# A change to a kernel

A Trainium2 kernel in raw Bass. Each change is traced through the code before it is run; then its result is given, and at the end why.

## The inputs

From the reference program:

~~~python
kernel_name = 'mk_cond_resid_d4_seqx_r4_1ca3c1'
~~~

The reference program's inputs, by name, type and shape:

~~~text
x: float32 [32, 64, 1024]
itok_B_0_15: int32 [32]
itok_B_2_6: int32 [32]
itok_B_78_3631: int32 [32]
itok_B_0_31: int32 [32]
L0_cond_weights: float32 [16, 64, 64]
L1_cond_W_gate: float32 [2752, 1024]
L1_cond_W_up: float32 [2752, 1024]
L1_cond_W_down: float32 [1024, 2752]
L1_cond_A_gate: float32 [1, 16, 16, 1024]
L1_cond_B_gate: float32 [1, 16, 2752, 16]
L1_cond_A_up: float32 [1, 16, 16, 1024]
L1_cond_B_up: float32 [1, 16, 2752, 16]
L1_cond_A_down: float32 [1, 16, 16, 2752]
L1_cond_B_down: float32 [1, 16, 1024, 16]
L2_cond_log_dt: float32 [64]
L2_cond_C: float32 [64, 64, 2]
L2_cond_log_A_real: float32 [64, 64]
L2_cond_A_imag: float32 [64, 64]
L2_cond_D: float32 [64]
L3_cond_weights: float32 [32, 64, 64]
L3_cond_biases: float32 [32, 1, 64]
~~~

## The kernel

This version passes the check below. Parts that the changes do not touch are left out, as marked.

~~~python
from contextlib import ExitStack
import concourse.bass as bass
import numpy as np
from concourse import mybir
ALU = mybir.AluOpType
ACT = mybir.ActivationFunctionType
F32 = mybir.dt.float32
F32R = mybir.dt.float32r
I32 = mybir.dt.int32
P = 128
B, C, T = 32, 64, 1024
F, RANK = 2752, 16
NCOND, NLORA, NSUBJ = 16, 16, 32
NST = 64
NCH = 4
CB = B // NCH
TOK = CB * C
KB = T // P
PAIRS = B // 2
CP = CB // 2
FULL = F // P
# ... lines 22 to 39 stand in the diff
def build(nc, x, cond, lora, length, subj, w0, wgu, wd, agu, ad, bgu, bd, log_dt, c_ri, log_ar, a_im,
          d_skip, w3, bias, out):
    ctx = ExitStack()
    with ctx:
        def sem(name):
            return ctx.enter_context(nc.semaphore(name))
        def dram(name, shape):
# ... lines 47 to 54 stand in the diff
        def place(at, items):
            tiles = []
            for name, shape, dt in items:
                tiles.append(nc.alloc_sbuf_tensor_at(name, shape, dt, offset=at))
# ... lines 59 to 77 stand in the diff
        (ex_x, ex_k, ex_r, ex_p, ex_t, ex_i), at = place(at, [
            (n, [P, 2, C], I32 if n == "ex_i" else F32) for n in "ex_x ex_k ex_r ex_p ex_t ex_i".split()])
        s |= {"dt_": ex_x[:, 0, :], "ea": ex_x[:, 1, :]}
        (jj, ph, drow, last, dexp, vv, ve, uu, ue, ux, rr, ksb, kzero), _ = place(at, [
            ("jj", [P, LS], F32), ("ph", [P, 1], F32), ("drow", [1, C], F32),
            ("last", [1, LS], F32), ("dexp", [1, C, LS], F32),
# ... lines 84 to 93 stand in the diff
        par_in = sem("par_in")
        consts = sem("consts")
        w0_in = sem("w0_in")
        w0_ready = sem("w0_ready")
# ... lines 98 to 103 stand in the diff
        l0_lo = sem("l0_lo")
        raw_in = [sem(f"raw_in{i}") for i in range(2)]
        hi_done = [sem(f"hi_done{i}") for i in range(2)]
        lo_done = [sem(f"lo_done{i}") for i in range(2)]
        unit_done = [sem(f"unit_done{i}") for i in range(2)]
        t_step = sem("t_step")
        t_ready = sem("t_ready")
        silu_done = sem("silu_done")
        mul_done = sem("mul_done")
        act_hi_done = sem("act_hi_done")
        act_done = sem("act_done")
# ... lines 115 to 121 stand in the diff
        x1_in = sem("x1_in")
        toep_in = [sem(f"toep_in{i}") for i in range(TRING)]
        ug_ready = sem("ug_ready")
# ... lines 125 to 133 left out
        CREDIT_CONV, CREDIT_Y, CREDIT_X1 = TRING, 2, 2
# ... lines 135 to 137 left out
        xr = x.rearrange("(c q p) t -> c p q t", c=NCH, q=CP)
        outr = out.rearrange("(n p) t -> n p t", p=P)
        def split_views(u):
# ... lines 141 to 157 stand in the diff
                for q in range(CP):
                    if not (isinstance(c, int) and c == 0):
                        sp.wait_ge(l0_done, (c - 1) * CP + q + 1)
                    sp.dma_start(xn[:, q, :], xr[c, :, q, :]).then_inc(x_in[q], 16)
            def load_unit(c, u, parts):
                i = u % 2
                sp.wait_ge(lo_done[i], nth(c, u))
                for dst, src in parts:
                    sp.dma_start(dst, src).then_inc(raw_in[i], 16)
# ... lines 167 to 173 stand in the diff
                                      agu_of[c, :, u * n + g * n // 2:u * n + (g + 1) * n // 2])
                                     for g in range(2)])
                with sp.Fori(0, FULL) as f:
# ... lines 177 to 187 stand in the diff
                    dst = flat(u % 2, 0, CB * w).rearrange("p (b w) -> p b w", w=w)
                    load_unit(c, u, [(dst[:, b:b + CB // 2, :],
                                      ad_of[c, :, b:b + CB // 2, k0 * RANK:k1 * RANK])
# ... lines 191 to 221 stand in the diff
            for i in range(2):
                sp.wait_ge(out_stored[i], 16 * PAIRS // 2)
        @block.gpsimd
        def _(pool):
            pool.dma_start(ids[0:1, 0, :], cond).then_inc(ids_in, 16)
            pool.dma_start(ids[0:1, 1, :], lora).then_inc(ids_in, 16)
            pool.dma_start(ids[0:1, 2, :], subj).then_inc(ids_in, 16)
            made = [0]
            def const(ins):
                ins.then_inc(consts, 1)
                made[0] += 1
                pool.wait_ge(consts, made[0])
            def select(tile, op, fill, base, pattern, m):
                const(pool.affine_select(out=tile, in_=tile, compare_op=op, fill=fill, base=base,
                                         pattern=pattern, channel_multiplier=m))
# ... lines 237 to 240 left out
            const(pool.memset(last[:, :], 0.0))
            const(pool.memset(last[0:1, LS - 1:LS], 1.0))
            const(pool.memset(dexp[:, :, :], 0.0))
# ... lines 244 to 289 stand in the diff
                    pool.wait_ge(conv_done, g * URING + (j + 1 - URING + CREDIT_CONV))
                    pool.tensor_copy(ug[:, j, :, :].rearrange("p l (c b) -> p l c b", c=NCH),
                                     x1h[:, :, :, :, g * URING + j]).then_inc(ug_ready, 1)
        @block.scalar
        def _(act):
            def load(dst, src):
                act.dma_start(dst, src).then_inc(par_in, 16)
# ... lines 297 to 299 left out
            for g in range(2):
                rows = slice(64 * g, 64 * g + 64)
# ... lines 302 to 321 left out
            act.dma_start(k_dram[:, T:KROW], kzero[:, :]).then_inc(k_stored, 16)
            act.dma_start(k_dram[:, 0:T].rearrange("h (a j) -> a h j", j=LS), ksb[:, :, :]).then_inc(k_stored, 16)
            def hi(c, u):
                i = u % 2
# ... lines 326 to 335 stand in the diff
                for q in range(CP):
                    act.wait_ge(l0_done, c * CP + q + 1)
                    b = L0B + 2 * (q % 2)
                    act.activation(xhi[:, :, q * P:(q + 1) * P],
                                   ps[:, b:b + 2, :].rearrange("p b (k m) -> p (b k) m", m=P),
                                   ACT.Copy).then_inc(l0_hi, 1)
                with act.Fori(0, FULL) as f:
# ... lines 343 to 349 stand in the diff
                    act.activation(silu[:, :], ps[:, GATE, :], ACT.Silu).then_inc(silu_done, 1)
                u = 2 + GU - 1
                hi(c, u)
                hi(c, u + 1)
                act.wait_ge(unit_done[0], nth(c, u) + 1)
                act.wait_ge(mul_done, c * FB + FULL + 1)
                act.activation(silu[0:REST, :], ps[0:REST, GATE, :], ACT.Silu).then_inc(silu_done, 1)
# ... lines 357 to 362 stand in the diff
                hi(c, U_DOWN + 1)
                with act.Fori(0, KB // 2 - 1) as h:
                    for par in range(2):
                        for i in range(2):
# ... lines 367 to 379 stand in the diff
                    act.wait_ge(conv_done, g * TRING + (j + 1))
                    act.activation(toep[:, j, :], rtoep[:, j, ::-1], ACT.Copy).then_inc(toep_ready, 1)
            for n in range(PAIRS):
# ... lines 383 to 386 left out
                act.activation(x2n[:, n % 2, :], ps[:, b:b + 2, :].rearrange("p a t -> p (a t)"),
                               ACT.Copy).then_inc(x2n_ready, 1)
        @block.tensor
        def _(pe):
            def products(bank, w, nblk, r_hi, r_lo, start, stop, first=0):
                for k in range(first, first + nblk):
                    for n, (wt, r) in enumerate(((whi, r_hi), (whi, r_lo), (wlo, r_hi))):
                        ins = pe.matmul(bank, wt[:, w, k, :], r(k), start=start and k == first and n == 0,
                                        stop=stop and k == first + nblk - 1 and n == 2)
                return ins
            pe.wait_ge(kg, KG_UV)
            per_bank = 512 // LS
            for h in range(C):
# ... lines 400 to 403 left out
                ins = pe.matmul(ps[0:LS, h // per_bank, hb * LS:(hb + 1) * LS], uu[:, h, :], vv[:, h, :],
                                start=False, stop=hb == per_bank - 1)
            ins.then_inc(kg, 1)
            pe.wait_ge(w0_ready, 1)
            with pe.Fori(0, NCH) as c:
                pe.wait_ge(x1_ready, c * KB + CREDIT_X1)
                for q in range(CP):
                    pe.wait_ge(x_in[q], c * 16 + 16)
                    if q >= 2:
                        pe.wait_ge(l0_lo, c * CP + q - 1)
                    b = L0B + 2 * (q % 2)
# ... lines 415 to 421 stand in the diff
                    pe.wait_ge(l0_lo, c * CP + 2 * u + 2)
                    pe.wait_ge(lo_done[u], nth(c, u) + 1)
                    t0 = u * TOK // 2
                    products(ps[:, DOWN + u, 0:TOK // 2], u, KB, lambda k: xhi[:, k, t0:t0 + TOK // 2],
                             lambda k: xlo[:, k, t0:t0 + TOK // 2], True, True).then_inc(unit_done[u], 1)
                def x_hi(k):
# ... lines 428 to 436 stand in the diff
                    pe.wait_ge(lo_done[0], nth(c, 2) + f + 1)
                    products(ps[:, GATE, :], 0, KB, x_hi, x_lo, True, False)
                    pe.wait_ge(t_ready, c * 5 + 5)
                    lora_b(ps[:, GATE, :], 0, KB, 0).then_inc(unit_done[0], 1)
                    pe.wait_ge(mul_done, c * FB + f + 1)
                    pe.wait_ge(lo_done[1], nth(c, 2) + f + 1)
                    products(ps[:, UP, :], 1, KB, x_hi, x_lo, True, False)
                    lora_b(ps[:, UP, :], 1, KB, 1).then_inc(unit_done[1], 1)
                u = 2 + GU - 1
# ... lines 446 to 477 stand in the diff
                    pe.wait_ge(toep_ready, h + (1 + TRING))
                    pe.wait_ge(ug_ready, h + 1)
# ... lines 480 to 482 left out
                    for d in range(KB):
                        ins = pe.matmul(y[:, d * B:], toep[:, j, d * P:(d + 1) * P], u[:, 0:(KB - d) * B],
                                        start=d == 0, stop=d == KB - 1)
                    ins.then_inc(conv_done, 1)
            pe.wait_ge(x2_done, C + CREDIT_Y)
            pe.wait_ge(w3_ready, 1)
            def turn(n):
                if n >= 2:
                    pe.wait_ge(x2n_ready, n - 1)
                for k in range(KB):
                    ins = pe.transpose(ps[:, 2 * (n % 2) + k // 4, (k % 4) * P:(k % 4) * P + P],
                                       x1s[:, n // CP, k, (n % CP) * P:(n % CP) * P + P], ident[:, :])
                ins.then_inc(turned, 1)
            turn(0)
            for n in range(PAIRS):
                if n + 1 < PAIRS:
                    turn(n + 1)
                pe.wait_ge(x2n_ready, n + 1)
# ... lines 501 to 507 stand in the diff
        def _(dve):
            for i in range(2):
                dve.sem_inc(lo_done[i], 1)
                dve.sem_inc(unit_done[i], 1)
                dve.sem_inc(x1_stored[i], 16)
            dve.sem_inc(silu_done, 1)
            dve.sem_inc(mul_done, 1)
            dve.sem_inc(act_done, 1)
            dve.sem_inc(t_ready, 1)
            dve.sem_inc(x2_done, CREDIT_Y)
            dve.sem_inc(x1_ready, CREDIT_X1)
            dve.sem_inc(conv_done, CREDIT_CONV)
            dve.sem_inc(toep_ready, TRING)
# ... lines 521 to 643 left out
            after()
            did(tt(uu[:, :, :], uu[:, :, :], ux[:, :, :], ALU.add))
# ... lines 646 to 707 stand in the diff
                    dve.wait_ge(l0_hi, c * CP + q + 1)
                    b = L0B + 2 * (q % 2)
                    sl = slice(q * P, (q + 1) * P)
# ... lines 711 to 730 stand in the diff
                            gate_up(c, f - 1, full, ps[:, UP, :])
                u = 2 + GU - 1
                lo(c, u)
                dve.wait_ge(unit_done[1], nth(c, u - 1) + 1)
                gate_up(c, FULL - 1, full, ps[:, UP, :])
                lo(c, u + 1)
                lo(c, u + 2)
                gate_up(c, FULL, slice(0, REST), ps[REST:P, GATE, :])
# ... lines 739 to 768 stand in the diff
                    h = g * 2 + j
                    dve.wait_ge(conv_done, h + (1 + CREDIT_CONV))
# ... lines 771 to 775 left out
                    tt(xh, xh, yv[:, j, :, :].rearrange("p l (c b) -> p l c b", c=NCH),
                       ALU.add).then_inc(x2_done, 1)
            for n in range(PAIRS):
# ... lines 779 to 781 left out
                ts(ostage[:, n % 2, :], ps[:, 4 + 2 * (n % 2):6 + 2 * (n % 2), :].rearrange("p a t -> p (a t)"),
                   bcol[:, n:n + 1], None, ALU.add).then_inc(out_ready, 1)
def blocks(a, n):
    return a.reshape(n, P, -1).transpose(1, 0, 2)
def kernel(x, itok_B_0_15, itok_B_2_6, itok_B_78_3631, itok_B_0_31, L0_cond_weights, L1_cond_W_gate,
# ... lines 787 to 792 left out
    cut = FULL * P
# ... lines 794 to 798 left out
    wgu = w.reshape(KB, P, GU, P).transpose(2, 1, 0, 3)
    bg = n(L1_cond_B_gate)[0].transpose(0, 2, 1).reshape(NLORA * RANK, F)
# ... lines 801 to 815 stand in the diff
        "w0": n(L0_cond_weights), "wgu": wgu, "wd": wd, "agu": agu, "ad": ad, "bgu": bgu, "bd": bd,
        "log_dt": n(L2_cond_log_dt), "c_ri": n(L2_cond_C).transpose(2, 1, 0), "log_ar": n(L2_cond_log_A_real).T,
# ... lines 818 to 828 left out
~~~

## The check

Each version is built for the chip and then run in the instruction-level simulator with its race detector on. The run must end, and the outputs must be finite and agree with the reference within bounds. A version can fail by a data race, a semaphore race, a deadlock, NaN or inf, wrong values, a read of memory that it has not written, or a refusal by the build. The simulator fills memory that was never written with NaN and refuses most reads of bytes that still belong to an earlier tile.

## Change 1, to the kernel above

~~~diff
--- before.py
+++ after.py
@@ -22,18 +22,20 @@
 REST = F - FULL * P
 FB = FULL + 1
 GU = 2 * FULL + 1
-HALF = FB // 2
+D0 = 12
+HB = CB // 2
+HT = TOK // 2
 AD_UNITS = ((0, 8), (8, 15), (15, 22))
 UNITS = 2 + GU + len(AD_UNITS) + 2 * KB
 U_DOWN = 2 + GU + len(AD_UNITS)
 US = UNITS // 2
-assert REST * 2 == P and UNITS % 2 == 0 and U_DOWN % 2 == 0 and TOK == 512
+assert REST * 2 == P and HB * RANK * 2 == P and UNITS % 2 == 0 and U_DOWN % 2 == 0 and TOK == 512
 LS = 32
 KROW = T + P
 TRING, URING = 4, 4
 ROUND = 1.5 * 2.0 ** 23
 LN2_HI, LN2_LO = 0.693359375, -2.12194440e-4
-CONSTS_KERNEL, CONSTS = 6, 19
+CONSTS_KERNEL, CONSTS = 6, 16
 KG_TH, KG_EXP, KG_SIN = 17, 24, 42
 KG_UV = 83
 TWO_PI = 6.283185
@@ -47,8 +49,8 @@
             return nc.dram_tensor(name, shape, F32).ap()
         agu_of = dram("agu_of_batches", (NCH, P, CB * 2 * KB * RANK))
         ad_of = dram("ad_of_batches", (NCH, P, CB, FB * RANK))
-        bgu_of = dram("bgu_of_batches", (NCH, P, (GU + 1) * P))
-        bd_of = dram("bd_of_batches", (NCH, P, T))
+        bgu_of = dram("bgu_of_batches", (NCH, P, GU + 1, 2, P))
+        bd_of = dram("bd_of_batches", (NCH, P, KB, 2, P))
         x1_dram = dram("x1_dram", (NCH, P, KB, TOK))
         k_dram = dram("k_dram", (C, KROW))
         base = (nc.sbuf_base + 63) // 64 * 64
@@ -59,19 +61,25 @@
                 at += (int(np.prod(shape[1:])) * 4 + 63) // 64 * 64
             assert at <= nc.sbuf_usable_end, (at, nc.sbuf_usable_end)
             return tiles, at
-        (ids, ident, w0bd, mask4, mask8, len_i, len_f), at = place(base, [
-            ("ids", [1, 4, B], I32), ("ident", [P, P], F32), ("w0bd", [P, PAIRS, P], F32),
-            ("mask4", [P, CB // 2], F32), ("mask8", [P, CB], F32),
-            ("len_i", [P, B], I32), ("len_f", [P, B], F32)])
+        (ids, ident, wbd, mask4, len_i, len_f, mask, bcol, ug), at = place(base, [
+            ("ids", [1, 4, B], I32), ("ident", [P, P], F32), ("wbd", [P, PAIRS, P], F32),
+            ("mask4", [P, HB], F32),
+            ("len_i", [P, B], I32), ("len_f", [P, B], F32),
+            ("mask", [P, KB, B], F32), ("bcol", [P, PAIRS], F32), ("ug", [P, URING, KB, B], F32)])
         stage_base = at
-        (xn, xhi, xlo, raw, whi, wlo, t_hi, t_lo, t32, silu, act32, x1out), at = place(stage_base, [
-            ("xn", [P, CP, T], F32), ("xhi", [P, KB, TOK], F32R), ("xlo", [P, KB, TOK], F32R),
+        (xn,), at = place(stage_base, [("xn", [P, CP, T], F32)])
+        (t32, silu, act32, x1out, spare), at = place(at, [
+            ("t32", [P, TOK], F32), ("silu", [P, TOK], F32), ("act32", [P, TOK], F32),
+            ("x1out", [P, 2, TOK], F32), ("spare", [P, KB - 5, TOK], F32)])
+        (xlo, xhi), raw_base = place(at, [("xlo", [P, KB, TOK], F32R), ("xhi", [P, KB, TOK], F32R)])
+        (x1s,), end = place(stage_base, [("x1s", [P, NCH, KB, TOK], F32)])
+        assert end == raw_base
+        (raw, whi, wlo, t_hl), at = place(raw_base, [
             ("raw", [P, 2, 12, P], F32), ("whi", [P, 2, 12, P], F32R), ("wlo", [P, 2, 12, P], F32R),
-            ("t_hi", [P, 2, TOK], F32R), ("t_lo", [P, 2, TOK], F32R), ("t32", [P, TOK], F32),
-            ("silu", [P, TOK], F32), ("act32", [P, TOK], F32), ("x1out", [P, 2, TOK], F32)])
+            ("t_hl", [P, 2, 2, HT], F32R)])
         act_base = at
         (act_hi, act_lo), at = place(act_base, [
-            ("act_hi", [P, FB, TOK], F32R), ("act_lo", [P, FB, TOK], F32R)])
+            ("act_hi", [P, FB, TOK], F32R), ("act_lo", [P, FULL, TOK], F32R)])
         small = "aim cre cim adt w1 w2 adt32 wc tmp th s1 c1 sh em er ei n2 qr qi cr ci al be".split()
         sm, at = place(act_base, [("s4_" + n, [P, C], F32) for n in small])
         s = dict(zip(small, sm))
@@ -84,10 +92,10 @@
             ("vv", [P, C, LS], F32), ("ve", [P, C, LS], F32), ("uu", [P, C, LS], F32),
             ("ue", [P, C, LS], F32), ("ux", [P, C, LS], F32), ("rr", [P, C, LS], F32),
             ("ksb", [LS, C, LS], F32), ("kzero", [C, P], F32)])
-        (rtoep, toep, mask, yv, ug, bcol, w3bd, x2n, ostage, x1s), _ = place(stage_base, [
-            ("rtoep", [P, TRING, T], F32), ("toep", [P, TRING, T], F32), ("mask", [P, KB, B], F32), ("yv", [P, 2, KB, B], F32),
-            ("ug", [P, URING, KB, B], F32), ("bcol", [P, PAIRS], F32), ("w3bd", [P, PAIRS, P], F32),
-            ("x2n", [P, 2, T], F32), ("ostage", [P, 2, T], F32), ("x1s", [P, NCH, KB, TOK], F32)])
+        (rtoep, toep, yv, x2n, ostage), _ = place(raw_base, [
+            ("rtoep", [P, TRING, T], F32), ("toep", [P, TRING, T], F32), ("yv", [P, 2, KB, B], F32),
+            ("x2n", [P, 2, T], F32), ("ostage", [P, 2, T], F32)])
+        RAW_TILES = 2 * 12 * P // T
         ps = ctx.enter_context(nc.psum_tensor("ps", [P, 8, 512], F32))
         GATE, UP, DOWN, TDB, L0B = 0, 1, 2, 6, 4
         ids_in = sem("ids_in")
@@ -98,6 +106,7 @@
         gathered = sem("gathered")
         kg = sem("kernel_step")
         k_stored = sem("k_stored")
+        silu_table = sem("silu_table")
         x_in = [sem(f"x_in{q}") for q in range(CP)]
         l0_done = sem("l0_done")
         l0_hi = sem("l0_hi")
@@ -115,7 +124,6 @@
         res_step = sem("res_step")
         x1_ready = sem("x1_ready")
         x1_stored = [sem(f"x1_stored{i}") for i in range(2)]
-        conv_init = sem("conv_init")
         mask_ready = sem("mask_ready")
         w3_in = sem("w3_in")
         w3_ready = sem("w3_ready")
@@ -141,17 +149,18 @@
             i = u % 2
             if u < 2:
                 r = raw[:, i, 0:KB, :].rearrange("p a b -> p (a b)").rearrange(
-                    "p (b g k r) -> p g b k r", b=CB // 2, g=2, r=RANK)
-                return [(r[:, g], lambda t, g=g: t[:, i, 0:KB, :].rearrange(
-                    "p k (g b r) -> p g b k r", g=2, r=RANK)[:, g]) for g in range(2)]
+                    "p (b g k r) -> p g b k r", b=HB, g=2, r=RANK)
+                v = [t[:, i, 0:KB, :].rearrange("p k (g b r) -> p g b k r", g=2, r=RANK) for t in (whi, wlo)]
+                return [(r[:, g], v[0][:, g], v[1][:, g]) for g in range(2)]
             if U_DOWN > u >= 2 + GU:
                 k0, k1 = AD_UNITS[u - 2 - GU]
                 n = k1 - k0
                 r = raw[:, i, 0:n, :].rearrange("p a b -> p (a b)").rearrange(
-                    "p (b k r) -> p b k r", b=CB, r=RANK)
-                return [(r, lambda t: t[:, i, 0:n, :].rearrange("p k (b r) -> p b k r", r=RANK))]
-            n = KB + 2 if u == 1 + GU else KB + 1 if u < U_DOWN else HALF + u % 2
-            return [(raw[:, i, 0:n, :], lambda t: t[:, i, 0:n, :])]
+                    "p (f b k r) -> p f b k r", f=2, b=HB, r=RANK)
+                v = [t[:, i, 0:n, :].rearrange("p k (s b r) -> p s b k r", s=2, r=RANK) for t in (whi, wlo)]
+                return [(r[:, f], v[f][:, 0], v[f][:, 1]) for f in range(2)]
+            n = KB + 4 if u == 1 + GU else KB + 2 if u < U_DOWN else D0
+            return [(raw[:, i, 0:n, :], whi[:, i, 0:n, :], wlo[:, i, 0:n, :])]
         @block.sync
         def _(sp):
             def load_x(c):
@@ -167,7 +176,7 @@
             def flat(i, a, b):
                 return raw[:, i, :, :].rearrange("p a b -> p (a b)")[:, a:b]
             def chunk(c, last):
-                sp.wait_ge(gathered, (c * CB + CB) * 16 * 4)
+                sp.wait_ge(gathered, (c * CB + CB) * 16 * 6)
                 n = CB // 2 * 2 * KB * RANK
                 for u in range(2):
                     load_unit(c, u, [(flat(u, g * n // 2, (g + 1) * n // 2),
@@ -177,11 +186,12 @@
                     for g in range(2):
                         sp.wait_ge(lo_done[g], nth(c, 2) + f)
                         sp.dma_start(raw[:, g, 0:KB, :], wgu[2 * f + g]).then_inc(raw_in[g], 16)
-                        sp.dma_start(raw[:, g, KB, :],
-                                     bgu_of[c, :, bass.ds((2 * f + g) * P, P)]).then_inc(raw_in[g], 16)
+                        sp.dma_start(raw[:, g, KB:KB + 2, :], bgu_of[c, :, bass.ds(2 * f + g, 1)].rearrange(
+                            "p o f m -> p (o f) m")).then_inc(raw_in[g], 16)
                 u = 2 + GU - 1
                 load_unit(c, u, [(raw[:, 0, 0:KB, :], wgu[GU - 1]),
-                                 (flat(0, KB * P, (KB + 2) * P), bgu_of[c, :, (GU - 1) * P:(GU + 1) * P])])
+                                 (raw[:, 0, KB:KB + 4, :],
+                                  bgu_of[c, :, GU - 1:GU + 1].rearrange("p o f m -> p (o f) m"))])
                 for n, (k0, k1) in enumerate(AD_UNITS):
                     u = 2 + GU + n
                     w = (k1 - k0) * RANK
@@ -191,31 +201,58 @@
                                      for b in (0, CB // 2)])
                 if not last:
                     load_x(c + 1)
-                with sp.Fori(0, KB) as lb:
+                else:
+                    sp.wait_ge(l0_done, NCH * CP)
+                    for i in range(2):
+                        sp.wait_ge(x1_stored[i], 16 + 16 * (NCH - 1) * KB // 2)
+                    sp.dma_start(x1s[:, 0, :, :], x1_dram[0]).then_inc(x1_in, 16)
+                def load_down(lb):
                     for i in range(2):
                         sp.wait_ge(lo_done[i], nth(c, U_DOWN) + lb)
                         if i == 0:
-                            sp.dma_start(raw[:, 0, 0:6, :], wd[lb, 0, :, 0:6, :]).then_inc(raw_in[0], 16)
-                            sp.dma_start(raw[:, 0, 6:HALF, :], wd[lb, 0, :, 6:HALF, :]).then_inc(raw_in[0], 16)
+                            for k in (0, D0 // 2):
+                                sp.dma_start(raw[:, 0, k:k + D0 // 2, :],
+                                             wd[lb, :, k:k + D0 // 2, :]).then_inc(raw_in[0], 16)
                         else:
-                            sp.dma_start(raw[:, 1, 0:HALF, :], wd[lb, 1]).then_inc(raw_in[1], 16)
-                            sp.dma_start(raw[:, 1, HALF, :],
-                                         bd_of[c, :, bass.ds(lb * P, P)]).then_inc(raw_in[1], 16)
+                            sp.dma_start(raw[:, 1, 0:FB - D0, :], wd[lb, :, D0:FB, :]).then_inc(raw_in[1], 16)
+                            sp.dma_start(raw[:, 1, FB - D0:D0, :], bd_of[c, :, bass.ds(lb, 1)].rearrange(
+                                "p o f m -> p (o f) m")).then_inc(raw_in[1], 16)
+                if not last:
+                    with sp.Fori(0, KB) as lb:
+                        load_down(lb)
+                    return
+                for lb in range(2):
+                    load_down(lb)
+                sp.wait_ge(t_ready, 1 + NCH * 5)
+                sp.wait_ge(act_done, 1 + NCH * FB)
+                sp.dma_start(x1s[:, 1, :, :], x1_dram[1]).then_inc(x1_in, 16)
+                with sp.Fori(2, KB) as lb:
+                    load_down(lb)
             load_x(0)
             with sp.Fori(0, NCH - 1) as c:
                 chunk(c, False)
             chunk(NCH - 1, True)
-            sp.wait_ge(unit_done[1], NCH * US + 1)
+            def load_x1(k0, k1):
+                sp.wait_ge(x1_ready, CREDIT_X1 + (NCH - 1) * KB + k1)
+                sp.dma_start(x1s[:, 2, k0:k1, :], x1_dram[2, :, k0:k1, :]).then_inc(x1_in, 16)
+            kt = bass.AP(k_dram.tensor, 0, [[KROW, C], [1, P], [1, T]])
+            def load_toep(h, j):
+                sp.dma_start(rtoep[:, j, :], kt[h]).then_inc(toep_in[j], 16)
+            load_x1(0, KB - 2)
+            load_x1(KB - 2, KB - 1)
+            sp.wait_ge(k_stored, 32)
             for i in range(2):
-                sp.wait_ge(x1_stored[i], 16 + 16 * NCH * KB // 2)
-            for c in range(NCH):
-                sp.dma_start(x1s[:, c, :, :], x1_dram[c]).then_inc(x1_in, 16)
-            sp.wait_ge(k_stored, 32)
-            kt = bass.AP(k_dram.tensor, 0, [[KROW, C], [1, P], [1, T]])
-            with sp.Fori(0, C // TRING) as g:
+                sp.wait_ge(lo_done[i], 1 + NCH * US)
+            for j in range(RAW_TILES):
+                load_toep(j, j)
+            load_x1(KB - 1, KB)
+            sp.wait_ge(unit_done[1], 1 + NCH * US)
+            for j in range(RAW_TILES, TRING):
+                load_toep(j, j)
+            with sp.Fori(1, C // TRING) as g:
                 for j in range(TRING):
                     sp.wait_ge(toep_ready, g * TRING + (j + 1))
-                    sp.dma_start(rtoep[:, j, :], kt[g * TRING + j]).then_inc(toep_in[j], 16)
+                    load_toep(g * TRING + j, j)
             for n in range(PAIRS):
                 sp.wait_ge(out_ready, n + 1)
                 sp.dma_start(outr[n], ostage[:, n % 2, :]).then_inc(out_stored[n % 2], 16)
@@ -244,46 +281,53 @@
             assert made[0] == CONSTS_KERNEL
             const(pool.memset(ident[:, :], 0.0))
             select(ident[:, :], ALU.not_equal, 1.0, 0, [[-1, P]], 1)
-            halves = [(mask4[64 * g:64 * g + 64, :], CB // 2) for g in range(2)]
-            for m, n in [(mask8[:, :], CB)] + halves:
+            for m in (mask4[0:64, :], mask4[64:P, :]):
                 const(pool.memset(m, 0.5))
-                select(m, ALU.is_ge, 0.0, 0, [[-RANK, n]], 1)
-                select(m, ALU.is_ge, 0.0, RANK - 1, [[RANK, n]], -1)
+                select(m, ALU.is_ge, 0.0, 0, [[-RANK, HB]], 1)
+                select(m, ALU.is_ge, 0.0, RANK - 1, [[RANK, HB]], -1)
             const(pool.memset(kzero[:, :], 0.0))
-            const(pool.memset(w0bd[:, :, :], 0.0))
+            const(pool.memset(wbd[:, :, :], 0.0))
             assert made[0] == CONSTS
             pool.wait_ge(ids_in, 48)
-            w0v = w0bd[:, :, :].rearrange("p n (g d) -> p n g d", g=2)
+            wv = wbd[:, :, :].rearrange("p n (g d) -> p n g d", g=2)
             with pool.Fori(0, PAIRS) as n:
                 for g in range(2):
                     k = pool.value_load(ids[0:1, 0, bass.ds(2 * n + g, 1)], min_val=0, max_val=NCOND - 1)
-                    pool.dma_start(w0v[64 * g:64 * g + 64, bass.ds(n, 1), g, :],
+                    pool.dma_start(wv[64 * g:64 * g + 64, bass.ds(n, 1), g, :],
                                    w0[bass.ds(k, 1)].rearrange("o c d -> c o d")).then_inc(w0_in, 16)
             with pool.Fori(0, NCH) as c:
-                with pool.Fori(0, CB) as b:
-                    k = pool.value_load(ids[0:1, 1, bass.ds(c * CB + b, 1)], min_val=0, max_val=NLORA - 1)
-                    wa = 2 * KB * RANK
-                    pool.dma_start(agu_of[c, :, bass.ds(b * wa, wa)], agu[k]).then_inc(gathered, 16)
-                    pool.dma_start(bgu_of[c, bass.ds(b * RANK, RANK), :], bgu[k]).then_inc(gathered, 16)
-                    pool.dma_start(ad_of[c, :, b, :], ad[k]).then_inc(gathered, 16)
-                    pool.dma_start(bd_of[c, bass.ds(b * RANK, RANK), :], bd[k]).then_inc(gathered, 16)
-                pool.wait_ge(gathered, (c * CB + CB) * 16 * 4)
-            pool.wait_ge(unit_done[1], NCH * US + 1)
-            for i in range(2):
-                pool.wait_ge(x1_stored[i], 16 + 16 * NCH * KB // 2)
-            pool.memset(w3bd[:, :, :], 0.0).then_inc(conv_init, 1)
+                for half in range(2):
+                    with pool.Fori(0, HB) as b:
+                        k = pool.value_load(ids[0:1, 1, bass.ds(c * CB + b + half * HB, 1)], min_val=0,
+                                            max_val=NLORA - 1)
+                        wa = 2 * KB * RANK
+                        pool.dma_start(agu_of[c, :, bass.ds((b + half * HB) * wa, wa)],
+                                       agu[k]).then_inc(gathered, 16)
+                        pool.dma_start(ad_of[c, :, b + half * HB, :], ad[k]).then_inc(gathered, 16)
+                        for twice in range(2):
+                            rows = bass.ds(b * RANK + twice * HB * RANK, RANK)
+                            pool.dma_start(bgu_of[c, rows, :, half, :], bgu[k]).then_inc(gathered, 16)
+                            pool.dma_start(bd_of[c, rows, :, half, :], bd[k]).then_inc(gathered, 16)
+                pool.wait_ge(gathered, (c * CB + CB) * 16 * 6)
+            pool.wait_ge(t_step, 1)
             pool.iota(mask[:, :, :], pattern=[[P, KB], [0, B]], base=0, channel_multiplier=1,
                       allow_small_or_imprecise_dtypes=True).then_inc(mask_ready, 1)
-            pool.wait_ge(conv_init, 1)
-            w3v = w3bd[:, :, :].rearrange("p n (g d) -> p n g d", g=2)
+            pool.wait_ge(mask_ready, 1)
+            pool.tensor_tensor(mask[:, :, :], mask[:, :, :], len_f[:, :].unsqueeze(1).to_broadcast([P, KB, B]),
+                               ALU.is_lt).then_inc(mask_ready, 1)
+            pool.wait_ge(l0_done, NCH * CP)
             with pool.Fori(0, PAIRS) as n:
                 for g in range(2):
                     k = pool.value_load(ids[0:1, 2, bass.ds(2 * n + g, 1)], min_val=0, max_val=NSUBJ - 1)
-                    pool.dma_start(w3v[64 * g:64 * g + 64, bass.ds(n, 1), g, :],
+                    pool.dma_start(wv[64 * g:64 * g + 64, bass.ds(n, 1), g, :],
                                    w3[bass.ds(k, 1)].rearrange("o c d -> c o d")).then_inc(w3_in, 16)
                     pool.dma_start(bcol[64 * g:64 * g + 64, bass.ds(n, 1)],
                                    bias[bass.ds(k, 1), :].rearrange("o d -> d o")).then_inc(w3_in, 16)
-            pool.wait_ge(x1_in, 16 * NCH)
+            pool.wait_ge(w3_in, 2 * 16 * B)
+            pool.tensor_tensor(wbd[:, :, :], wbd[:, :, :], ident[:, :].unsqueeze(1).to_broadcast([P, PAIRS, P]),
+                               ALU.add).then_inc(w3_ready, 1)
+            pool.wait_ge(x1_in, 16 * 5)
+            pool.wait_ge(x1_ready, CREDIT_X1 + NCH * KB)
             x1h = x1s[:, :, :, :].rearrange("p c l (b h) -> p l c b h", h=C)
             with pool.Fori(0, C // URING) as g:
                 for j in range(URING):
@@ -326,10 +370,12 @@
                 n = nth(c, u)
                 act.wait_ge(raw_in[i], n * 32)
                 act.wait_ge(unit_done[i], n)
-                for r, w in split_views(u):
-                    ins = act.activation(w(whi), r, ACT.Copy)
+                for r, w_hi, _ in split_views(u):
+                    ins = act.activation(w_hi, r, ACT.Copy)
                 ins.then_inc(hi_done[i], 1)
-            with act.Fori(0, NCH) as c:
+            act.activation(silu[0:1, 0:1], drow[0:1, 0:1], ACT.Silu).then_inc(silu_table, 1)
+            act.wait_ge(silu_table, 1)
+            def chunk(c, last):
                 hi(c, 0)
                 hi(c, 1)
                 act.wait_ge(x1_ready, c * KB + CREDIT_X1)
@@ -343,7 +389,7 @@
                     for g in range(2):
                         act.wait_ge(raw_in[g], (nth(c, 2) + f) * 32)
                         act.wait_ge(unit_done[g], nth(c, 2) + f)
-                        act.activation(whi[:, g, 0:KB + 1, :], raw[:, g, 0:KB + 1, :],
+                        act.activation(whi[:, g, 0:KB + 2, :], raw[:, g, 0:KB + 2, :],
                                        ACT.Copy).then_inc(hi_done[g], 1)
                     act.wait_ge(unit_done[0], nth(c, 2) + f + 1)
                     act.wait_ge(mul_done, c * FB + f + 1)
@@ -357,6 +403,8 @@
                 hi(c, u + 2)
                 hi(c, u + 3)
                 def store(lb, par):
+                    if last:
+                        return
                     act.wait_ge(x1_ready, c * KB + lb + (1 + CREDIT_X1))
                     act.dma_start(x1_dram[c, :, lb, :], x1out[:, par, :]).then_inc(x1_stored[par], 16)
                 hi(c, U_DOWN)
@@ -367,13 +415,16 @@
                             n = nth(c, U_DOWN) + h * 2 + (par + 1)
                             act.wait_ge(raw_in[i], n * 32)
                             act.wait_ge(unit_done[i], n)
-                            act.activation(whi[:, i, 0:HALF + i, :], raw[:, i, 0:HALF + i, :],
-                                           ACT.Copy).then_inc(hi_done[i], 1)
+                            act.activation(whi[:, i, :, :], raw[:, i, :, :], ACT.Copy).then_inc(hi_done[i], 1)
                         store(h * 2 + par, par)
                 hi(c, UNITS - 2)
                 hi(c, UNITS - 1)
                 store(KB - 2, 0)
                 store(KB - 1, 1)
+            with act.Fori(0, NCH - 1) as c:
+                chunk(c, False)
+            chunk(NCH - 1, True)
+            act.wait_ge(unit_done[1], 1 + NCH * US)
             with act.Fori(0, C // TRING) as g:
                 for j in range(TRING):
                     act.wait_ge(toep_in[j], g * 16 + 16)
@@ -415,7 +466,7 @@
                     for k in range(KB):
                         ins = pe.matmul(ps[:, b + k // 4, (k % 4) * P:(k % 4) * P + P],
                                         xn[:, q, k * P:(k + 1) * P],
-                                        w0bd[:, bass.ds(c * CP + q, 1), :].rearrange("p o d -> p (o d)"),
+                                        wbd[:, bass.ds(c * CP + q, 1), :].rearrange("p o d -> p (o d)"),
                                         start=True, stop=True)
                     ins.then_inc(l0_done, 1)
                 for u in range(2):
@@ -428,9 +479,11 @@
                     return xhi[:, k, :]
                 def x_lo(k):
                     return xlo[:, k, :]
-                def lora_b(bank, w, k, g, cols=slice(0, P)):
-                    for n, (wt, t) in enumerate(((whi, t_hi), (whi, t_lo), (wlo, t_hi))):
-                        ins = pe.matmul(bank, wt[:, w, k, cols], t[:, g, :], start=False, stop=n == 2)
+                def lora_b(bank, w, k, g, stop=True):
+                    for half in range(2):
+                        for n, wt in enumerate((whi, wlo)):
+                            ins = pe.matmul(bank[:, half * HT:half * HT + HT], wt[:, w, k + half, :],
+                                            t_hl[:, g, half, :], start=False, stop=stop and half == 1 and n == 1)
                     return ins
                 with pe.Fori(0, FULL) as f:
                     pe.wait_ge(silu_done, c * FB + f + 1)
@@ -446,32 +499,37 @@
                 pe.wait_ge(silu_done, c * FB + FULL + 1)
                 pe.wait_ge(lo_done[0], nth(c, u) + 1)
                 products(ps[:, GATE, :], 0, KB, x_hi, x_lo, True, False)
-                lora_rest = ((whi, t_hi), (whi, t_lo), (wlo, t_hi))
-                for n, (wt, t) in enumerate(lora_rest):
-                    pe.matmul(ps[:, GATE, :], wt[:, 0, KB, :], t[:, 0, :], start=False, stop=False)
-                for n, (wt, t) in enumerate(lora_rest):
-                    ins = pe.matmul(ps[:, GATE, :], wt[:, 0, KB + 1, :], t[:, 1, :], start=False, stop=n == 2)
-                ins.then_inc(unit_done[0], 1)
+                lora_b(ps[:, GATE, :], 0, KB, 0, stop=False)
+                lora_b(ps[:, GATE, :], 0, KB + 2, 1).then_inc(unit_done[0], 1)
                 for n, (k0, k1) in enumerate(AD_UNITS):
                     u = 2 + GU + n
                     pe.wait_ge(act_done, c * FB + k1 + 1)
                     pe.wait_ge(lo_done[u % 2], nth(c, u) + 1)
-                    products(ps[:, TDB, :], u % 2, k1 - k0, lambda k: act_hi[:, k0 + k, :],
-                             lambda k: act_lo[:, k0 + k, :], n == 0,
-                             n == len(AD_UNITS) - 1).then_inc(unit_done[u % 2], 1)
+                    for k in range(k0, k1):
+                        for half in range(2):
+                            w = (whi, wlo)[half][:, u % 2, k - k0, :]
+                            cols = slice(half * HT, half * HT + HT)
+                            ins = pe.matmul(ps[:, TDB + half, 0:HT], w, act_hi[:, k, cols], start=k == 0,
+                                            stop=k == FULL)
+                            if k < FULL:
+                                pe.matmul(ps[0:P // 2, TDB + half, 0:HT], w[:, 0:P // 2], act_lo[:, k, cols],
+                                          start=False, stop=False)
+                    ins.then_inc(unit_done[u % 2], 1)
                 with pe.Fori(0, KB // 2) as h:
                     for par in range(2):
                         bank = ps[:, DOWN + par, :]
                         n = nth(c, U_DOWN) + h * 2 + par
                         pe.wait_ge(x1_ready, c * KB + h * 2 + (par + CREDIT_X1 - 1))
                         pe.wait_ge(lo_done[0], n + 1)
-                        products(bank, 0, HALF, lambda k: act_hi[:, k, :], lambda k: act_lo[:, k, :],
+                        products(bank, 0, D0, lambda k: act_hi[:, k, :], lambda k: act_lo[:, k, :],
                                  True, False).then_inc(unit_done[0], 1)
                         pe.wait_ge(lo_done[1], n + 1)
-                        products(bank, 1, HALF, lambda k: act_hi[:, HALF + k, :],
-                                 lambda k: act_lo[:, HALF + k, :], False, False)
+                        products(bank, 1, FULL - D0, lambda k: act_hi[:, D0 + k, :],
+                                 lambda k: act_lo[:, D0 + k, :], False, False)
+                        for wt in (whi, wlo):
+                            pe.matmul(bank, wt[:, 1, FULL - D0, :], act_hi[:, FULL, :], start=False, stop=False)
                         pe.wait_ge(t_ready, c * 5 + 6)
-                        lora_b(bank, 1, HALF, 0).then_inc(unit_done[1], 1)
+                        lora_b(bank, 1, FB - D0, 0).then_inc(unit_done[1], 1)
             with pe.Fori(0, C // TRING) as g:
                 for j in range(TRING):
                     h = g * TRING + j
@@ -501,7 +559,7 @@
                 if n >= 2:
                     pe.wait_ge(out_ready, n - 1)
                 for k in range(2):
-                    ins = pe.matmul(ps[:, 4 + 2 * (n % 2) + k, :], w3bd[:, n, :],
+                    ins = pe.matmul(ps[:, 4 + 2 * (n % 2) + k, :], wbd[:, n, :],
                                     x2n[:, n % 2, k * 512:(k + 1) * 512], start=True, stop=True)
                 ins.then_inc(l3_done, 1)
         @block.vector
@@ -646,62 +704,82 @@
             assert step[0] == KG_UV, step
             dve.wait_ge(consts, CONSTS)
             dve.wait_ge(w0_in, 16 * B)
-            tt(w0bd[:, :, :], w0bd[:, :, :], ident[:, :].unsqueeze(1).to_broadcast([P, PAIRS, P]),
+            tt(wbd[:, :, :], wbd[:, :, :], ident[:, :].unsqueeze(1).to_broadcast([P, PAIRS, P]),
                ALU.add).then_inc(w0_ready, 1)
-            dve.memset(t_hi[:, :, :].bitcast(F32), 0.0).then_inc(t_step, 1)
-            dve.memset(t_lo[:, :, :].bitcast(F32), 0.0).then_inc(t_step, 1)
             step[0] += 1
             after()
             did(dve.tensor_copy(ksb[:, :, :].rearrange("p h j -> p (h j)"),
                                 ps[0:LS, 0:4, :].rearrange("p a b -> p (a b)")))
             dve.wait_ge(k_stored, 32)
-            dve.memset(act_hi[REST:P, FB - 1, :].bitcast(F32), 0.0).then_inc(t_step, 1)
-            dve.memset(act_lo[REST:P, FB - 1, :].bitcast(F32), 0.0).then_inc(t_step, 1)
-            dve.wait_ge(t_step, 5)
             def f32(t):
                 return t.bitcast(F32)
             def lo(c, u):
                 i = u % 2
                 dve.wait_ge(hi_done[i], nth(c, u))
-                for r, w in split_views(u):
-                    ins = tt(w(wlo), r, f32(w(whi)), ALU.subtract)
+                for r, w_hi, w_lo in split_views(u):
+                    ins = tt(w_lo, r, f32(w_hi), ALU.subtract)
                 ins.then_inc(lo_done[i], 1)
-            TS0 = 5
+            TS0 = 1
             TSC = 10
-            def lora_t(c, piece, src, rows, cols, g, m, bats):
-                n = TS0 + 2 * piece
-                base_ = c * TSC
-                dve.wait_ge(t_ready, c * 5 + (piece + 1))
-                dst = t32[rows, cols].rearrange("p (b n) -> p b n", b=bats)
-                tt(dst, src.rearrange("p (b n) -> p b n", b=bats),
-                   m.unsqueeze(2).to_broadcast([src.shape[0], bats, C]), ALU.mult).then_inc(t_step, 1)
-                dve.wait_ge(t_step, base_ + n + 1)
-                dve.tensor_copy(t_hi[rows, g, cols], t32[rows, cols]).then_inc(t_step, 1)
-                dve.wait_ge(t_step, base_ + n + 2)
-                tt(t_lo[rows, g, cols], t32[rows, cols], f32(t_hi[rows, g, cols]),
-                   ALU.subtract).then_inc(t_ready, 1)
+            def lora_t_gate_up(c, u):
+                n = c * TSC + TS0 + 3 * u
+                dve.wait_ge(t_ready, c * 5 + 1)
+                cols = slice(u * HT, u * HT + HT)
+                tt(t32[:, cols].rearrange("p (b n) -> p b n", n=C),
+                   ps[:, DOWN + u, 0:HT].rearrange("p (b n) -> p b n", n=C),
+                   mask4[:, :].unsqueeze(2).to_broadcast([P, HB, C]), ALU.mult).then_inc(t_step, 1)
+                dve.wait_ge(t_step, n + 1)
+                for g in range(2):
+                    mine = slice(64 * g, 64 * g + 64)
+                    dve.tensor_copy(t_hl[mine, g, u, :], t32[mine, cols]).then_inc(t_step, 1)
+                for g in range(2):
+                    mine, other = slice(64 * g, 64 * g + 64), slice(64 - 64 * g, P - 64 * g)
+                    dve.wait_ge(t_step, n + 2 + g)
+                    tt(t_hl[other, g, u, :], t32[mine, cols], f32(t_hl[mine, g, u, :]),
+                       ALU.subtract).then_inc(t_ready, 1)
+            def lora_t_down(c):
+                n = c * TSC + TS0 + 6
+                top = t32[0:64, :]
+                halves = top.rearrange("p (f n) -> p f n", n=HT)
+                dve.wait_ge(t_ready, c * 5 + 5)
+                dve.tensor_copy(halves, ps[64:P, TDB:TDB + 2, 0:HT]).then_inc(t_step, 1)
+                dve.wait_ge(t_step, n + 1)
+                tt(halves, halves, ps[0:64, TDB:TDB + 2, 0:HT], ALU.add).then_inc(t_step, 1)
+                dve.wait_ge(t_step, n + 2)
+                by_batch = top.rearrange("p (f b n) -> p f b n", f=2, n=C)
+                tt(by_batch, by_batch, mask4[0:64, :].unsqueeze(1).unsqueeze(3).to_broadcast([64, 2, HB, C]),
+                   ALU.mult).then_inc(t_step, 1)
+                dve.wait_ge(t_step, n + 3)
+                dve.tensor_copy(t_hl[0:64, 0, :, :], halves).then_inc(t_step, 1)
+                dve.wait_ge(t_step, n + 4)
+                tt(t_hl[64:P, 0, :, :], halves, f32(t_hl[0:64, 0, :, :]), ALU.subtract).then_inc(t_ready, 1)
+            full = slice(0, P)
             def gate_up(c, f, rows, up):
                 n = c * FB + f
                 dve.wait_ge(silu_done, n + 2)
                 dve.wait_ge(act_done, n + 1)
                 tt(act32[rows, :], silu[rows, :], up, ALU.mult).then_inc(mul_done, 1)
                 dve.wait_ge(mul_done, n + 2)
-                a_hi = act_hi[rows, bass.ds(f, 1), :].rearrange("p o t -> p (o t)")
-                a_lo = act_lo[rows, bass.ds(f, 1), :].rearrange("p o t -> p (o t)")
+                if rows == full:
+                    a_hi, a_lo = (t[:, bass.ds(f, 1), :].rearrange("p o t -> p (o t)") for t in (act_hi, act_lo))
+                else:
+                    a_hi, a_lo = act_hi[rows, FULL, :], act_hi[REST:P, FULL, :]
                 dve.tensor_copy(a_hi, act32[rows, :]).then_inc(act_hi_done, 1)
                 dve.wait_ge(act_hi_done, n + 1)
                 tt(a_lo, act32[rows, :], f32(a_hi), ALU.subtract).then_inc(act_done, 1)
-            def residual(c, lb, par, free):
+            def residual(c, lb, par, last):
                 dve.wait_ge(unit_done[1], nth(c, U_DOWN + 1) + lb + 1)
-                dve.wait_ge(x1_stored[par], free)
-                o = x1out[:, par, :]
+                if last:
+                    o = x1s[:, NCH - 1, bass.ds(lb, 1), :].rearrange("p o t -> p (o t)")
+                else:
+                    dve.wait_ge(x1_stored[par], c * (KB // 2 * 16) + (lb - par) * 8 + 16)
+                    o = x1out[:, par, :]
                 tt(o, ps[:, DOWN + par, :], f32(xhi[:, bass.ds(lb, 1), :]).rearrange("p o t -> p (o t)"),
                    ALU.add).then_inc(res_step, 1)
                 dve.wait_ge(res_step, c * KB + lb + 1)
                 tt(o, o, f32(xlo[:, bass.ds(lb, 1), :]).rearrange("p o t -> p (o t)"),
                    ALU.add).then_inc(x1_ready, 1)
-            full = slice(0, P)
-            with dve.Fori(0, NCH) as c:
+            def chunk(c, last):
                 lo(c, 0)
                 lo(c, 1)
                 for q in range(CP):
@@ -711,20 +789,14 @@
                     tt(xlo[:, :, sl], ps[:, b:b + 2, :].rearrange("p b (k m) -> p (b k) m", m=P),
                        f32(xhi[:, :, sl]), ALU.subtract).then_inc(l0_lo, 1)
                 lo(c, 2)
-                piece = 0
                 for u in range(2):
                     dve.wait_ge(unit_done[u], nth(c, u) + 1)
-                    for g in range(2):
-                        rows = slice(64 * u, 64 * u + 64)
-                        cols = slice(u * TOK // 2, (u + 1) * TOK // 2)
-                        lora_t(c, piece, ps[64 * g:64 * g + 64, DOWN + u, 0:TOK // 2], rows, cols, g,
-                               mask4[64 * g:64 * g + 64, :], CB // 2)
-                        piece += 1
+                    lora_t_gate_up(c, u)
                 lo(c, 3)
                 with dve.Fori(1, FULL) as f:
                     for g in range(2):
                         dve.wait_ge(hi_done[g], nth(c, 2) + f)
-                        tt(wlo[:, g, 0:KB + 1, :], raw[:, g, 0:KB + 1, :], f32(whi[:, g, 0:KB + 1, :]),
+                        tt(wlo[:, g, 0:KB + 2, :], raw[:, g, 0:KB + 2, :], f32(whi[:, g, 0:KB + 2, :]),
                            ALU.subtract).then_inc(lo_done[g], 1)
                         if g == 0:
                             dve.wait_ge(unit_done[1], nth(c, 2) + f)
@@ -739,30 +811,27 @@
                 lo(c, u + 3)
                 lo(c, U_DOWN)
                 dve.wait_ge(unit_done[1], nth(c, U_DOWN - 1) + 1)
-                lora_t(c, 4, ps[:, TDB, :], full, slice(0, TOK), 0, mask8[:, :], CB)
+                lora_t_down(c)
                 lo(c, U_DOWN + 1)
                 with dve.Fori(0, KB // 2 - 1) as h:
                     for par in range(2):
                         lb = h * 2 + par
                         for i in range(2):
                             dve.wait_ge(hi_done[i], nth(c, U_DOWN) + lb + 1)
-                            tt(wlo[:, i, 0:HALF + i, :], raw[:, i, 0:HALF + i, :],
-                               f32(whi[:, i, 0:HALF + i, :]), ALU.subtract).then_inc(lo_done[i], 1)
+                            tt(wlo[:, i, :, :], raw[:, i, :, :], f32(whi[:, i, :, :]), ALU.subtract).then_inc(lo_done[i], 1)
                             if i == 0:
-                                residual(c, lb, par, (c * (KB // 2) + h) * 16 + 16)
+                                residual(c, lb, par, last)
                 for lb in (KB - 2, KB - 1):
                     if lb == KB - 2:
                         lo(c, U_DOWN + 2 * (KB - 1))
-                    residual(c, lb, lb % 2, (c * (KB // 2) + lb // 2) * 16 + 16)
+                    residual(c, lb, lb % 2, last)
                     if lb == KB - 2:
                         lo(c, U_DOWN + 2 * (KB - 1) + 1)
-            dve.wait_ge(mask_ready, 1)
-            dve.wait_ge(w3_in, 2 * 16 * B)
-            tt(w3bd[:, :, :], w3bd[:, :, :], ident[:, :].unsqueeze(1).to_broadcast([P, PAIRS, P]),
-               ALU.add).then_inc(w3_ready, 1)
-            tt(mask[:, :, :], mask[:, :, :], len_f[:, :].unsqueeze(1).to_broadcast([P, KB, B]),
-               ALU.is_lt).then_inc(mask_ready, 1)
+            with dve.Fori(0, NCH - 1) as c:
+                chunk(c, False)
+            chunk(NCH - 1, True)
             dve.wait_ge(mask_ready, 2)
+            dve.wait_ge(x1_in, 16 * 5)
             x1h = x1s[:, :, :, :].rearrange("p c l (b h) -> p l c b h", h=C)
             with dve.Fori(0, C // 2) as g:
                 for j in range(2):
@@ -801,15 +870,16 @@
     bu = n(L1_cond_B_up)[0].transpose(0, 2, 1).reshape(NLORA * RANK, F)
     zero = np.zeros((NLORA * RANK, REST), np.float32)
     bgu = np.concatenate([gate_up_blocks(bg, bu, 0).reshape(NLORA * RANK, -1), bg[:, cut:], zero, zero,
-                          bu[:, cut:]], 1).reshape(NLORA, RANK, (GU + 1) * P)
+                          bu[:, cut:]], 1).reshape(NLORA, RANK, GU + 1, P)
     a = np.stack([n(L1_cond_A_gate)[0], n(L1_cond_A_up)[0]], 1)
     agu = a.reshape(NLORA, 2, RANK, KB, P).transpose(0, 4, 1, 3, 2).reshape(NLORA, P, -1)
-    pad = FB * P - F
-    ad = np.pad(n(L1_cond_A_down)[0], ((0, 0), (0, 0), (0, pad)))
+    ad = n(L1_cond_A_down)[0]
+    ad = np.concatenate([ad, ad[:, :, cut:]], 2)
     ad = ad.reshape(NLORA, RANK, FB, P).transpose(0, 3, 2, 1).reshape(NLORA, P, -1)
-    wd = np.pad(n(L1_cond_W_down).T, ((0, pad), (0, 0)))
-    wd = wd.reshape(2, HALF, P, KB, P).transpose(3, 0, 2, 1, 4)
-    bd = n(L1_cond_B_down)[0].transpose(0, 2, 1)
+    wd = n(L1_cond_W_down).T
+    wd = np.concatenate([wd, wd[cut:]], 0)
+    wd = wd.reshape(FB, P, KB, P).transpose(2, 1, 0, 3)
+    bd = n(L1_cond_B_down)[0].transpose(0, 2, 1).reshape(NLORA, RANK, KB, P)
     arrays = {
         "x": n(x).reshape(B * C, T), "cond": n(itok_B_0_15).reshape(1, B), "lora": n(itok_B_2_6).reshape(1, B),
         "length": n(itok_B_78_3631), "subj": n(itok_B_0_31).reshape(1, B),
~~~

### Trace

1. The diff, hunk by hunk.
- Constants: D0=12, HB=4, HT=256, CONSTS 16.
- DRAM: `bgu_of` and `bd_of` gain a two-way half axis.
- SBUF: `wbd`, `mask`, `bcol`, `ug` become persistent. `x1s` overlays xn, t32..spare, xlo and xhi. `t_hl` replaces t_hi/t_lo. `act_lo` loses its last block. Convolution tiles sit at `raw_base`.
- Semaphores: `silu_table` added, `conv_init` removed.
- `split_views` returns triples, and AD units spread over whi and wlo.
- sync: new load shapes, early x1s loads, early toep loads.
- gpsimd: six gathers per batch, mask and wbd finished there.
- scalar: dummy Silu, 12-block copies, last chunk peeled.
- tensor: `lora_b` by halves, AD products into banks 6 and 7, down split 12/10.
- vector: new lora_t functions, last-block a_lo inside act_hi, last residual into x1s.
- Host: last half block of ad and wd duplicated.

2. Space. Persistent bytes are 512+512+8192+64+128+128+1024+64+4096 = 14720. The stage holds 16384 (xn) + 16384 (t32 to spare) + 32768 = 65536, which equals x1s at 4·8·512·4, so `assert end == raw_base` holds. raw/whi/wlo take 36864 and t_hl 4096. act_hi is 22·2048 = 45056 and act_lo 43008. The sum is 209280, against 212992 for 208 KiB: 3712 bytes remain for the unseen base. No overflow is shown.

3. Constants: 6 + ident 2 + masks 6 + kzero + wbd = 16, as stated. For `gathered`, agu and ad plus two each of bgu and bd make 6 per batch, matching both waits.

4. Gate/up LoRA. Output rows are 64g+16b+r, and mask4 keeps one batch of four. t_hl holds the hi part in its own 64 rows and the lo part in the others; both copies of B hold the same rows. whi and wlo times that stack give the complete product. In `tt(t_hl[other...], t32[mine...], t_hl[mine...])` both inputs start in the same quadrant. t_step adds 3 per u and 4 in down, 10 in all = TSC; TS0=1 follows from the old 5 less four memsets. t_ready adds 4+1 per chunk.

5. Last block. `a_hi, a_lo = act_hi[rows, FULL, :], act_hi[REST:P, FULL, :]` fills all 128 rows. The duplicated wd and ad rows make hi+lo correct, and the removed zero memsets leave no unwritten read. Down unit 1 has 9 full blocks, the mixed block at 9 and B at 10 and 11: exactly 12.

6. x1s overlays. Slot 0 waits for l0_done 16 and x1_stored 208 each (16+16·3·4), so xn is free and chunks 0 to 2 are stored. Slot 1 waits for t_ready 21 and act_done 89, the last uses of t32, silu and act32; x1out is unused in the last chunk. Slot 2 blocks 0..5 wait for x1_ready 32, which is 2+24+6. Slot 3 is written in place by the residual over its own xhi block. x1_in reaches 80 from five DMAs. These close.

7. Toeplitz. Tiles 0..2 fill raw's 12288 bytes after lo_done 129. Tile 3 lies over whi and waits for unit_done[1] 129, as does ACT before writing toep. Fori(1,16) begins at toep_ready 5, so tile 0 was consumed.

8. wbd. Pool waits for l0_done 16 before w3 lands. The 64×64 diagonal blocks are wholly overwritten and the off-diagonal zeros survive. Pool waits for w3_in 1024 and adds ident, and PE waits for w3_ready. For mask, Pool waits t_step 1, whose producer line is left out; TS0=1 agrees with one such step.

9. Dummy Silu reads drow; its writer is left out. drow's bytes are later act_hi, which DVE writes only after silu_done, incremented by a later ACT instruction. This closes on that side.

10. AD units have indices 45, 46, 47 in slots 1, 0, 1. Does `unit_done` cover all reads of the slot? The loop has
`ins = pe.matmul(ps[:, TDB + half, 0:HT], w, act_hi[:, k, cols], ...)` and then, for k < FULL, `pe.matmul(ps[0:P // 2, TDB + half, 0:HT], w[:, 0:P // 2], act_lo[:, k, cols], ...)` without assigning `ins`. After the loops comes `ins.then_inc(unit_done[u % 2], 1)`. For unit 45 (k up to 7) and unit 46 (k up to 14) the increment sits on the second-to-last matmul. The last one, half 1, still reads wlo and is not covered. For unit 47 the last k is 21 = FULL, with no trailing matmul, so it is covered.

11. Unit 45: the uncovered matmul reads wlo[:, 1, 7, 0:64]. The next user of slot 1 is unit 47 with n=7, writing blocks 0..6 only. Block 7 is next touched by unit 49, after unit 47's increment. PE matmuls complete in program order (the Trainium skill, TensorE page), so this one closes.

12. Unit 46: the uncovered matmul reads wlo[:, 0, 14-8=6, 0:64]. The next user of slot 0 is unit 48. ACT's `hi(c, U_DOWN)` waits for raw_in[0] and for unit_done[0] at unit 46's count, then writes whi[:, 0, 0:12]; that is not wlo. DVE's `lo(c, U_DOWN)` then waits only for hi_done[0] and writes wlo[:, 0, 0:12], block 6 included. Is anything else ordering DVE after that matmul? The next PE increment is unit 47's unit_done[1], and DVE's `wait_ge(unit_done[1], nth(c, U_DOWN - 1) + 1)` comes after `lo(c, U_DOWN)`. ACT's earlier hi(c, 47) waited only for unit 45. SP's raw loads wait for lo_done, not for a later PE event. The write and the read are unordered in every chunk.

13. By timing, ACT copies 1536 elements per partition between the increment and the DVE write, while one 256-column matmul is short, so values would probably survive. The ordering itself is absent: the increment is a completion signal for its own instruction, not for the next one.

14. PSUM. Banks 6 and 7 serve both L0 with odd q and TDB. PE waits for l0_lo c·4+4 before unit 1, and for t_ready c·5+6 before leaving the chunk, so both directions are ordered. DVE reads TDB only after unit 47, whose increment follows all matmuls.

15. Weighing. Arithmetic, counts and overlays trace through. The one fault is the unit 46 increment on the second-to-last matmul, leaving PE's read of wlo slot 0 block 6 unordered against DVE's write for unit 48. It first occurs in chunk 0. The forecast is a data-race report; the margin for passing is a detector that judges only by simulated time.

Verdict before the run: it fails with a data race (chance of passing: 17 in 100).

### Result

The version was refused by the build.

~~~text
AssertionError: tensor_tensor on nc.gpsimd: is_lt with in0 dt.float32, in1 dt.float32 and out dt.float32 has no Pool-engine datapath: with a floating-point out the Pool engine runs only pow, or add, subtract and mult on floating-point inputs (neuron-cc: NCC_IBIR766 "the Pool engine only supports pow/add/subtract/mult for float TensorTensor", or NCC_IXCG966 / NCC_IXCG083 when in0 is a 32- or 64-bit integer); use nc.vector.tensor_tensor
  line 896, in kernel: build(nc, out=out, **aps)
  line 261, in build: @block.gpsimd
  line 316, in _: pool.tensor_tensor(mask[:, :, :], mask[:, :, :], len_f[:, :].unsqueeze(1).to_broadcast([P, KB, B]),
~~~

## Trying a fix

The message refuses `tensor_tensor` on `nc.gpsimd`: `is_lt` with `in0`, `in1` and `out` all float32; with a floating-point out, Pool runs only pow, add, subtract and mult. The added `pool.tensor_tensor(mask..., ALU.is_lt)` set it off. Before the change DVE made this comparison. The other added Pool `tensor_tensor`, on `wbd`, is an add and stays. A repair must compare on an engine that allows it, after iota, and still bring `mask_ready` to 2. DVE just before its own wait does this, in persistent `mask`, without stalling the chunks. Pool's `t_step` wait served only the read of `len_f` and goes too. Separately, step 12's fault would show next: unit 46's increment misses the last matmul, so `ins` must name it.

~~~diff
--- before.py
+++ after.py
@@ -310,10 +310,6 @@
                             pool.dma_start(bd_of[c, rows, :, half, :], bd[k]).then_inc(gathered, 16)
                 pool.wait_ge(gathered, (c * CB + CB) * 16 * 6)
-            pool.wait_ge(t_step, 1)
             pool.iota(mask[:, :, :], pattern=[[P, KB], [0, B]], base=0, channel_multiplier=1,
                       allow_small_or_imprecise_dtypes=True).then_inc(mask_ready, 1)
-            pool.wait_ge(mask_ready, 1)
-            pool.tensor_tensor(mask[:, :, :], mask[:, :, :], len_f[:, :].unsqueeze(1).to_broadcast([P, KB, B]),
-                               ALU.is_lt).then_inc(mask_ready, 1)
             pool.wait_ge(l0_done, NCH * CP)
             with pool.Fori(0, PAIRS) as n:
@@ -513,5 +509,5 @@
                                             stop=k == FULL)
                             if k < FULL:
-                                pe.matmul(ps[0:P // 2, TDB + half, 0:HT], w[:, 0:P // 2], act_lo[:, k, cols],
+                                ins = pe.matmul(ps[0:P // 2, TDB + half, 0:HT], w[:, 0:P // 2], act_lo[:, k, cols],
                                           start=False, stop=False)
                     ins.then_inc(unit_done[u % 2], 1)
@@ -831,4 +827,7 @@
                 chunk(c, False)
             chunk(NCH - 1, True)
+            dve.wait_ge(mask_ready, 1)
+            tt(mask[:, :, :], mask[:, :, :], len_f[:, :].unsqueeze(1).to_broadcast([P, KB, B]),
+               ALU.is_lt).then_inc(mask_ready, 1)
             dve.wait_ge(mask_ready, 2)
             dve.wait_ge(x1_in, 16 * 5)
~~~

Pool keeps the iota and the float add, both outside the refusal. DVE waits for `mask_ready` 1, compares and waits for 2; its earlier `t_step` waits likely cover `len_f`, whose producer is left out. Unit 46's increment now follows its last read, and unit 47 still ends on the `FULL` matmul. Counts and space are unchanged. The risk is another fault that the refusal hid, in the left-out lines or the overlays, so passing is likely but not sure. Chance of passing: 75 in 100.

The patched version passed the check.

The run confirms that the build accepts the comparison in the vector block and that the patched version passes, though not on a chip. The patch removes the refused instruction. It gives up finishing `mask` on Pool: DVE now compares after its last chunk. The `ins` hunk was not run alone, so "step 12's fault would show next" is unproven: no run reported that race. The cover of `len_f` rests on a left-out line.

## Why change 1 failed

The deciding rule comes from the build's message: which operations a Pool `tensor_tensor` may run depends on the dtypes, and a comparison of float32 tiles with a float32 output is not among them. Waits and counts cannot change that. Before the change the same comparison stood in the vector block, where the rule for Pool does not apply.

On a chip. The build refuses this version, so no program exists and nothing reaches a chip.

The trace in hindsight. Step 8 went wrong. It covered the mask with "Pool waits t_step 1" and looked only at ordering; it did not set the operation and dtypes of the moved line against what Pool can run. The diff shows `ALU.is_lt` leaving the vector block for the Pool block, and the tile list shows F32.

Step 15's "The one fault" was therefore too strong, and its forecast of a data-race report was false: the build refuses this version before any run.

The gap of steps 10 to 12 is a separate matter and is there in the code: unit 46's `unit_done[0]` did not cover the trailing `act_lo` matmul's read of `wlo`. The patched version assigns that matmul to `ins`, so the increment now follows the read. The space sum of step 2 and the counts of steps 3, 6 and 7 recount correctly.

To carry over. When a change moves a `tensor_tensor` from the vector engine to Pool, check its ALU operation and its dtypes as well as its ordering: the build's message allows, with a floating-point out, only pow, or add, subtract and mult on floating-point inputs, so a comparison like `is_lt` is refused.
